# Reordering of the SP queue's loads and x-to-out copies in the conditioning phase

A Trainium2 kernel in raw Bass, reviewed for correctness before it was run.

## The reference

~~~python
import numpy as np
import jax
import jax.numpy as jnp
def _softmax(x, axis=-1):
    return jax.nn.softmax(x, axis=axis)
def _gelu(x):
    return jax.nn.gelu(x, approximate=True)
def _silu(x):
    return jax.nn.silu(x)
def _sigmoid(x):
    return jax.nn.sigmoid(x)
def _layernorm(x, axis=-1, eps=1e-05):
    m = jnp.mean(x, axis=axis, keepdims=True)
    v = jnp.var(x, axis=axis, keepdims=True)
    return (x - m) / jnp.sqrt(v + eps)
def _scatter_add(tgt, idx, src, axis=0):
    return tgt.at[idx].add(src)
def _segment_sum(src, seg, n):
    return jax.ops.segment_sum(src, seg, n)
kernel_name = 'mk_adaln_ffn_d1_seqx_r2_eb3615'
def setup_inputs(seed: int=0):
    np.random.seed(seed)
    _w = jnp.asarray
    def _rec_inputs():
        import jax
        import jax.numpy as jnp
        _rk = jax.random.key(seed)
        x = -0.0003929 + 0.9999 * jax.random.normal(jax.random.fold_in(_rk, 1), (4, 1024, 512), jnp.float32)
        _lenS = 1024 - jax.random.randint(jax.random.fold_in(_rk, 7), (4,), 0, max(1, 1024 // 4) + 1, jnp.int32)
        _lenS2 = 1024 - jax.random.randint(jax.random.fold_in(_rk, 8), (4,), 0, max(1, 1024 // 4) + 1, jnp.int32)
        itok_B_0_63 = jax.random.randint(jax.random.fold_in(_rk, 11), (4,), 0, 64, jnp.int32)
        return (x, itok_B_0_63)
    x, itok_B_0_63 = _rec_inputs()
    def _L0_cond_setup():
        import jax, jax.numpy as jnp
        import numpy as np
        NUM_CATEGORIES = 64
        INPUT_DIM = 512
        HIDDEN_DIM = 512
        B = 128
        S = 64
        key = jax.random.key(seed)
        kx, kc, kw = jax.random.split(key, 3)
        x = jax.random.normal(kx, (B, S, INPUT_DIM), dtype=jnp.float32)
        cat_ids = jax.random.randint(kc, (B,), 0, NUM_CATEGORIES, dtype=jnp.int32)
        W = 0.02 * jax.random.normal(kw, (NUM_CATEGORIES, INPUT_DIM, HIDDEN_DIM), dtype=jnp.float32)
        b = jnp.zeros((NUM_CATEGORIES, HIDDEN_DIM), dtype=jnp.float32)
        return {'x': x, 'cat_ids': cat_ids, 'W': W, 'b': b}
    _L0_cond_all = _L0_cond_setup()
    _L0_cond_in = {k: v for k, v in _L0_cond_all.items() if k in ('W', 'b')}
    del _L0_cond_all
    def _L0_ffn_setup():
        import math
        import jax, jax.numpy as jnp
        import numpy as np
        B, S, D, F, E = (8, 1024, 512, 2048, 8)
        CAPACITY_FACTOR = 1.0
        key = jax.random.key(seed)
        k1, k2, k3, k4 = jax.random.split(key, 4)
        x = jax.random.normal(k1, (B, S, D), dtype=jnp.float32)
        Wr = jax.random.normal(k2, (D, E), dtype=jnp.float32) * (1.0 / math.sqrt(D))
        W1 = jax.random.normal(k3, (E, D, F), dtype=jnp.float32) * (1.0 / math.sqrt(D))
        W2 = jax.random.normal(k4, (E, F, D), dtype=jnp.float32) * (1.0 / math.sqrt(F))
        return {'x': x, 'Wr': Wr, 'W1': W1, 'W2': W2}
    _L0_ffn_all = _L0_ffn_setup()
    _L0_ffn_in = {k: v for k, v in _L0_ffn_all.items() if k in ('Wr', 'W1', 'W2')}
    del _L0_ffn_all
    return {'x': x, 'itok_B_0_63': itok_B_0_63, 'L0_cond_W': _L0_cond_in['W'], 'L0_cond_b': _L0_cond_in['b'], 'L0_ffn_Wr': _L0_ffn_in['Wr'], 'L0_ffn_W1': _L0_ffn_in['W1'], 'L0_ffn_W2': _L0_ffn_in['W2']}
def reference(x, itok_B_0_63, L0_cond_W, L0_cond_b, L0_ffn_Wr, L0_ffn_W1, L0_ffn_W2):
    import jax
    import jax.numpy as jnp
    def _L0_cond_ref(x, cat_ids, W, b):
        import jax, jax.numpy as jnp
        import numpy as np
        NUM_CATEGORIES = 64
        INPUT_DIM = 512
        HIDDEN_DIM = 512
        B = 128
        S = 64
        selected_W = W[cat_ids]
        selected_b = b[cat_ids]
        out = jnp.einsum('bsd,bdh->bsh', x, selected_W) + selected_b[:, None, :]
        return out
    def _L0_ffn_ref(x, Wr, W1, W2):
        import math
        import jax, jax.numpy as jnp
        import numpy as np
        B, S, D, F, E = (8, 1024, 512, 2048, 8)
        CAPACITY_FACTOR = 1.0
        b, s, d = x.shape
        t = b * s
        cap = max(math.ceil(t * CAPACITY_FACTOR / E), 1)
        xf = x.reshape(t, d)
        probs = jax.nn.softmax(xf.astype(jnp.float32) @ Wr, axis=-1)
        eidx = jnp.argmax(probs, axis=-1)
        p_tok = jnp.take_along_axis(probs, eidx[:, None], axis=1)[:, 0]
        onehot = jax.nn.one_hot(eidx, E, dtype=jnp.int32)
        rank_all = jnp.cumsum(onehot, axis=0) - onehot
        rank = jnp.take_along_axis(rank_all, eidx[:, None], axis=1)[:, 0]
        keep = rank < cap
        slot = jnp.where(keep, rank, cap)
        dispatch = jnp.zeros((E, cap + 1), dtype=jnp.int32).at[eidx, slot].set(jnp.arange(t, dtype=jnp.int32))
        valid = jnp.zeros((E, cap + 1), dtype=bool).at[eidx, slot].set(keep)
        dispatch = dispatch[:, :cap]
        valid = valid[:, :cap]
        xe = xf[dispatch]
        h = jnp.maximum(jnp.einsum('ecd,edf->ecf', xe, W1), 0.0)
        ye = jnp.einsum('ecf,efd->ecd', h, W2)
        pe = p_tok[dispatch]
        ye = ye * (pe * valid.astype(ye.dtype))[:, :, None]
        y = jnp.zeros((t, d), dtype=x.dtype).at[dispatch.reshape(-1)].add(ye.reshape(E * cap, d).astype(x.dtype))
        return y.reshape(b, s, d)
    x = x + _L0_ffn_ref(_L0_cond_ref(x, itok_B_0_63, L0_cond_W, L0_cond_b), L0_ffn_Wr, L0_ffn_W1, L0_ffn_W2)
    return x
_drawn_inputs = setup_inputs
def setup_inputs(seed=0):
    import zlib
    import numpy as np
    out = dict(_drawn_inputs(seed))
    spreads = {'L0_cond_b': (0.0, 0.1)}
    factors = {}
    for name, (base, spread) in spreads.items():
        noise = np.random.default_rng([zlib.crc32(name.encode()), seed]).standard_normal(out[name].shape)
        drawn = base * np.exp(spread * noise) if base else spread * noise
        out[name] = jnp.asarray(drawn.astype(out[name].dtype))
    for name, factor in factors.items():
        out[name] = (out[name] * factor).astype(out[name].dtype)
    return out
~~~

## The kernel before

This version passed the check below.

~~~python
import concourse.bass as bass
from concourse import mybir
from contextlib import ExitStack
def moe_kernel(nc, x, x_t, cat, cond_w, cond_wt, cond_b, w_r, w_1, w_2, out, h_rows):
    f32, f32r = mybir.dt.float32, mybir.dt.float32r
    bf16, f16, u32 = mybir.dt.bfloat16, mybir.dt.float16, mybir.dt.uint32
    ALU = mybir.AluOpType
    ACTF = mybir.ActivationFunctionType
    AX = mybir.AxisListType
    P = 128
    TOKENS, D = x.shape
    E = w_r.shape[1]
    F = w_1.shape[2]
    CATS = cond_w.shape[0]
    BATCH = cat.shape[1]
    CAP = TOKENS // E
    DK = D // P
    CH = 512
    TPC = CH // P
    NCH = TOKENS // CH
    NT = TOKENS // P
    CPB = NCH // BATCH
    SB = CAP // P
    FT = F // P
    QF = CH // P
    QN = F // CH
    HI, LO = 0, 1
    ROUTE = [1, 3, 5] + [TPC * (c - 1) for c in range(3, NCH)]
    CHOOSE = [n + 1 for n in ROUTE]
    PLACE = [n + 2 for n in ROUTE]
    FILL = [n + 4 for n in ROUTE]
    PRODUCT = [0] + [ROUTE[CPB * b] - (2 if b > 1 else 1) for b in range(1, BATCH)]
    SPLIT_W = [2 * TPC * b + n for b in range(BATCH - 1) for n in (1, 3, 4, 6)]
    KEEP_FIRST, KEEP_GATHER, KEEP_BLOCK = 16, 12, 3
    SPLIT_W1 = [NT - 8, NT - 5]
    SPLIT_W2 = [NT - 4, NT - 2]
    Q = 6
    SKIP = 2 * TOKENS
    ctx = ExitStack()
    with ctx:
        def sb(name, shape, dt):
            return ctx.enter_context(nc.sbuf_tensor(name, shape, dt))
        def sem(name):
            return ctx.enter_context(nc.semaphore(name))
        stage = sb("stage", [P, 4, DK, CH], f32)
        w1s = sb("w1_split", [P, 2, 2, DK, CH], f32r)
        w2s = sb("w2_split", [P, 2, 2, DK, CH], f32r)
        xts = sb("xt_split", [P, 4, 2, DK, CH], f32r)
        hts = xts[:, 2, 0, :, :].rearrange("p (r s) c -> p r s c", r=2)
        rows = sb("rows", [P, 2, TPC, D], f32)
        b_rows = sb("b_rows", [P, BATCH, D], f32)
        select = sb("select", [P, 2, TPC, CAP], bf16)
        logits_t = sb("logits_t", [16, 2, CH], f32)
        ident = sb("ident", [P, P], f32)
        iota_c = sb("iota_c", [P, CAP], f16)
        before = sb("before", [P, P], bf16)
        ones = sb("ones", [P, P], bf16)
        wr16 = sb("wr16", [P, DK, 16], f32)
        b_col = sb("b_col", [P, BATCH, DK], f32)
        cat_sb = sb("cat_sb", [1, BATCH], mybir.dt.int32)
        m_split = sb("m_split", [P, DK, 16], f32r)
        bias16 = sb("bias16", [16, 2], f32)
        zeros = sb("zeros", [P, CH], bf16)
        first_e = sb("first_e", [P, TPC, E], f32)
        lg = sb("lg", [P, TPC, E], f32)
        top = sb("top", [P, TPC], f32)
        diff = sb("diff", [P, 2, TPC, E], f32)
        score = sb("score", [P, TPC, E], f32)
        best = sb("best", [P, TPC], f32)
        onehot = sb("onehot", [P, 2, TPC, E], bf16)
        count = sb("count", [P, 2, E], bf16)
        added = sb("added", [P, E], f32)
        expo = sb("expo", [P, 2, TPC, E], f32)
        total = sb("total", [P, TPC], f32)
        prob = sb("prob", [P, TPC], f32)
        rest = sb("rest", [P, TPC], f32)
        payload = sb("payload", [P, NT, Q], bf16)
        packed = sb("packed", [P, 2, TPC, E, Q], bf16)
        ranks = sb("ranks", [P, TPC, E], f32)
        rank = sb("rank", [P, TPC], f32)
        table = sb("table", [P, SB, E, Q], f32)
        tok_f = sb("tok_f", [P, E, SB], f32)
        hole = sb("hole", [P, E, SB], f32)
        tok_all = sb("tok_all", [P, E, SB], u32)
        put_all = sb("put_all", [P, E, SB], u32)
        p_low = sb("p_low", [P, E, SB], f32)
        p_all = sb("p_all", [P, E, SB], f32)
        p_cur = sb("p_cur", [P, SB], f32)
        y_ps = ctx.enter_context(nc.psum_tensor("y_ps", [P, SB, D], f32))
        acc_ps = ctx.enter_context(nc.psum_tensor("acc_ps", [P, 2, CH], f32))
        tp_ps = ctx.enter_context(nc.psum_tensor("tp_ps", [P, 2, CH], f32))
        cond_ps = [acc_ps[:, 0, :], acc_ps[:, 1, :], tp_ps[:, 1, :]]
        table_ps = y_ps[:, 0, 0:SB * E * Q].rearrange("p (s n) -> p s n", s=SB)
        tok_ps = y_ps[:, 1, 0:TPC * 16].rearrange("p (t s) -> p t s", t=TPC)
        rank_ps = y_ps[:, 2, 0:TPC * E]
        m_ps = y_ps[:, 3, 0:DK * E].rearrange("p (m e) -> p m e", m=DK)
        bias_ps = y_ps[0:16, 3, DK * E:DK * E + 1]
        s_cat = sem("cat_loaded")
        s_const = sem("small_loaded")
        s_wr0 = sem("wr_zeroed")
        s_brow = sem("bias_rows_loaded")
        s_x0 = [sem(f"first_xt_block{k}") for k in range(DK)]
        s_w0 = [sem(f"first_cond_block{k}") for k in range(DK)]
        s_stage = [sem(f"stage{n}_full") for n in range(4)]
        s_mask = sem("masks_made")
        s_m = sem("m_product_done")
        s_msplit = sem("m_split_done")
        s_xhi = sem("xt_hi_done")
        s_xlo = sem("xt_lo_done")
        s_whi = sem("cond_hi_done")
        s_wlo = sem("cond_lo_done")
        s_lt = sem("logits_t_done")
        s_ltc = sem("logits_t_copied")
        s_lg = sem("logits_done")
        s_diff = sem("diff_done")
        s_exp = sem("exp_done")
        s_oh = sem("onehot_done")
        s_rank = sem("rank_done")
        s_sel = sem("select_done")
        s_tab = sem("table_step_done")
        s_dve = sem("vector_chain")
        s_acc = sem("acc_full")
        s_accf = sem("acc_free")
        s_hlast = sem("last_h_stored")
        s_hst = [sem(f"h_stored{n}") for n in range(2)]
        s_keep = sem("x_copied")
        s_idx = sem("tables_ready")
        s_hhi = sem("hidden_hi_done")
        s_w1hi = sem("w1_hi_done")
        s_w1lo = sem("w1_lo_done")
        s_w2hi = sem("w2_hi_done")
        s_w2lo = sem("w2_lo_done")
        s_tp = sem("xe_transposed")
        s_xehi = sem("xe_hi_done")
        s_xelo = sem("xe_lo_done")
        s_f2 = sem("outputs_full")
        s_pcur = sem("p_cur_done")
        s_y = sem("y_ps_read")
        s_hg = [sem(f"h_gathered{n}") for n in range(SB)]
        s_rows = sem("h_rows_here")
        s_xg = sem("x_gathered")
        s_put = sem("scattered")
        A_LOADS = [BATCH, BATCH - 1, BATCH - 1, BATCH]
        w1_v = w_1.rearrange("e (k p) f -> p e k f", p=P)
        w2_v = w_2.rearrange("e (q k p) d -> p (e q) k d", p=P, k=DK)
        xt_v = x_t.rearrange("(k p) n -> p k n", p=P)
        h_v = h_rows.rearrange("(c t p) d -> p c t d", p=P, t=TPC)
        block = ctx.enter_context(nc.Block())
        @block.sync
        def _(sp):
            def load_w1(e, q, slot):
                sp.dma_start(stage[:, slot, :, :],
                             w1_v[:, bass.ds(e, 1), :, q * CH:(q + 1) * CH].rearrange("p o k f -> p (o k) f")
                             ).then_inc(s_stage[slot], 16)
            def load_w2(n, slot):
                sp.dma_start(stage[:, 2 + slot, :, :],
                             w2_v[:, bass.ds(n, 1), :, :].rearrange("p o k d -> p (o k) d")
                             ).then_inc(s_stage[2 + slot], 16)
            sp.dma_start(cat_sb[0:1, :], cat).then_inc(s_cat, 16)
            sp.wait_ge(s_cat, 16)
            cats = [sp.value_load(cat_sb[0:1, b:b + 1], min_val=0, max_val=CATS - 1) for b in range(BATCH)]
            def cond_view(b):
                return cond_w[bass.ds(cats[b], 1), :, :].rearrange("o (k p) h -> p (o k) h", p=P)
            for k in range(DK):
                sp.dma_start(stage[:, 1, k, :], cond_view(0)[:, k, :]).then_inc(s_w0[k], 16)
            for b in range(BATCH):
                if b >= 1:
                    sp.wait_ge(s_m, b)
                sp.dma_start(stage[:, 0, :, :], cond_wt[bass.ds(cats[b], 1), :, :].rearrange(
                    "o (p k) d -> p (o k) d", p=P)).then_inc(s_stage[0], 16)
                if b == 0:
                    sp.wait_ge(s_wr0, 1)
                    sp.dma_start(wr16[:, :, 0:E], w_r.rearrange("(p k) e -> p k e", p=P)).then_inc(s_const, 16)
                    for bb in range(BATCH):
                        c_b = bass.ds(cats[bb], 1)
                        sp.dma_start(b_col[:, bb, :], cond_b[c_b, :].rearrange("o (p k) -> p (o k)", p=P)
                                     ).then_inc(s_const, 16)
                        sp.dma_start(b_rows[:, bb, :], cond_b[c_b, :].to_broadcast([P, D])
                                     ).then_inc(s_brow, 16)
                else:
                    sp.wait_ge(s_xlo, DK * (CPB * b - 1))
                    sp.dma_start(stage[:, 2, :, :], xt_v[:, :, CPB * b * CH:(CPB * b + 1) * CH]
                                 ).then_inc(s_stage[2], 16)
                    sp.wait_ge(s_wlo, DK * b)
                    sp.dma_start(stage[:, 1, :, :], cond_view(b)).then_inc(s_stage[1], 16)
                    sp.wait_ge(s_xlo, DK * CPB * b)
                    sp.dma_start(stage[:, 3, :, :], xt_v[:, :, (CPB * b + 1) * CH:(CPB * b + 2) * CH]
                                 ).then_inc(s_stage[3], 16)
                n = TOKENS // BATCH
                if b >= 1:
                    sp.dma_start(out[b * n:(b + 1) * n, :], x[b * n:(b + 1) * n, :]).then_inc(s_keep, 16)
                if b == 1:
                    sp.dma_start(out[0:n, :], x[0:n, :]).then_inc(s_keep, 16)
            sp.wait_ge(s_m, BATCH)
            load_w1(0, 0, 0)
            sp.wait_ge(s_xlo, DK * (NCH - 1))
            load_w2(0, 0)
            sp.wait_ge(s_wlo, DK * BATCH)
            load_w1(0, 1, 1)
            sp.wait_ge(s_xlo, DK * NCH)
            load_w2(1, 1)
            for t in range(TPC):
                sp.wait_ge(s_accf, TPC * (NCH - 1) + t + 1)
                sp.dma_start(h_v[:, NCH - 1, t, :], rows[:, (NCH - 1) % 2, t, :]).then_inc(s_hlast, 16)
            def load_later(e, q):
                later = q + 2
                sp.wait_ge(s_w1lo, e * (2 * QN) + 2 * (q + 1))
                load_w1(e + later // QN, later % QN, q % 2)
                sp.wait_ge(s_w2lo, e * (2 * QN) + 2 * (q + 1))
                load_w2(e * QN + later, q % 2)
            with sp.Fori(0, E - 1) as e:
                for q in range(QN):
                    load_later(e, q)
            for q in range(QN - 2):
                load_later(E - 1, q)
            sp.wait_ge(s_w1lo, 2 * (E * QN - 1))
            sp.sem_inc(s_stage[0], 16)
            sp.wait_ge(s_w2lo, 2 * (E * QN - 1))
            sp.sem_inc(s_stage[2], 16)
        @block.gpsimd
        def _(pool):
            nc.gpsimd.memset(ones[:, :], 1.0).then_inc(s_mask, 1)
            nc.gpsimd.memset(zeros[:, :], 0.0).then_inc(s_mask, 1)
            nc.gpsimd.memset(wr16[:, :, :], 0.0).then_inc(s_wr0, 1)
            nc.gpsimd.memset(ident[:, :], 0.0).then_inc(s_mask, 1)
            nc.gpsimd.memset(before[:, :], 1.0).then_inc(s_mask, 1)
            nc.gpsimd.memset(payload[:, :, :], 1.0).then_inc(s_mask, 1)
            nc.gpsimd.memset(count[:, 0, :], 0.0).then_inc(s_mask, 1)
            pool.wait_ge(s_mask, 6)
            nc.gpsimd.affine_select(out=ident[:, :], in_=ident[:, :], compare_op=ALU.not_equal, fill=1.0,
                                    base=0, pattern=[[-1, P]], channel_multiplier=1).then_inc(s_mask, 1)
            nc.gpsimd.affine_select(out=before[:, :], in_=before[:, :], compare_op=ALU.is_gt, fill=0.0,
                                    base=0, pattern=[[1, P]], channel_multiplier=-1).then_inc(s_mask, 1)
            nc.gpsimd.iota(iota_c[:, :], pattern=[[1, CAP]], base=0, channel_multiplier=0,
                           allow_small_or_imprecise_dtypes=True).then_inc(s_mask, 1)
            nc.gpsimd.iota(first_e[:, :, :], pattern=[[0, TPC], [-1, E]], base=E, channel_multiplier=0,
                           allow_small_or_imprecise_dtypes=True).then_inc(s_mask, 1)
            nc.gpsimd.iota(payload[:, :, 0], pattern=[[1, NT]], base=0, channel_multiplier=0,
                           allow_small_or_imprecise_dtypes=True).then_inc(s_mask, 1)
            nc.gpsimd.iota(payload[:, :, 1], pattern=[[0, NT]], base=0, channel_multiplier=1,
                           allow_small_or_imprecise_dtypes=True).then_inc(s_mask, 1)
            for c in range(NCH - 1):
                pool.wait_ge(s_accf, TPC * (c + 1))
                pool.dma_start(h_v[:, c, :, :], rows[:, c % 2, :, :]).then_inc(s_hst[c % 2], 16)
            def gather(which, source, e, done):
                for s in range(SB):
                    pool.indirect_dma_start(
                        out=rows[:, which, s, :], out_offset=None, in_=source,
                        in_offset=bass.IndirectOffsetOnAxis(ap=tok_all[:, e, s:s + 1], axis=0),
                        bounds_check=TOKENS - 1, oob_is_err=False).then_inc(done[s], 16)
            pool.wait_ge(s_idx, 1)
            pool.wait_ge(s_hst[0], 16 * (NCH // 2))
            pool.wait_ge(s_hst[1], 16 * (NCH // 2 - 1))
            pool.wait_ge(s_hlast, 16 * TPC)
            gather(0, h_rows, 0, s_hg)
            gather(1, x, 0, [s_xg] * SB)
            pool.wait_ge(s_tp, DK)
            gather(0, h_rows, 1, s_hg)
            pool.wait_ge(s_keep, 16 * BATCH)
            for e in range(E):
                for s in range(SB):
                    pool.wait_ge(s_hg[s], 16 * min(e + 2, E))
                pool.sem_inc(s_rows, 1)
                if e + 2 < E:
                    pool.wait_ge(s_tp, DK * (e + 2))
                    gather(0, h_rows, e + 2, s_hg)
                for s in range(SB):
                    pool.wait_ge(s_y, SB * e + s + 2)
                    pool.indirect_dma_start(
                        out=out, out_offset=bass.IndirectOffsetOnAxis(ap=put_all[:, e, s:s + 1], axis=0),
                        in_=rows[:, 1, s, :], in_offset=None,
                        bounds_check=TOKENS - 1, oob_is_err=False).then_inc(s_put, 16)
                pool.wait_ge(s_put, 16 * SB * (e + 1))
                if e + 1 < E:
                    gather(1, x, e + 1, [s_xg] * SB)
        @block.scalar
        def _(act):
            def split_xt(c, k):
                if c == 0:
                    act.wait_ge(s_x0[k], 16)
                else:
                    slot = 2 + c % 2
                    act.wait_ge(s_stage[slot], 16 * ((c + 1) // 2))
                if c >= 4:
                    act.wait_ge(s_acc, TPC * (c - 3))
                nc.scalar.activation(xts[:, c % 4, HI, k, :], stage[:, 2 + c % 2, k, :], ACTF.Copy
                                     ).then_inc(s_xhi, 1)
            def split_cond(b, k):
                if b == 0:
                    act.wait_ge(s_w0[k], 16)
                else:
                    act.wait_ge(s_stage[1], 16 * b)
                if b >= 2:
                    act.wait_ge(s_acc, TPC * CPB * (b - 1))
                nc.scalar.activation(w2s[:, b % 2, HI, k, :], stage[:, 1, k, :], ACTF.Copy
                                     ).then_inc(s_whi, 1)
            def copy_logits(c):
                act.wait_ge(s_msplit, c // CPB + 1)
                act.wait_ge(s_lt, c + 1)
                if c >= 2:
                    act.wait_ge(s_lg, c - 1)
                nc.scalar.activation(logits_t[:, c % 2, :], tp_ps[0:16, 0, :], ACTF.Identity,
                                     bias=bias16[:, (c // CPB) % 2:(c // CPB) % 2 + 1]).then_inc(s_ltc, 1)
            def exps(c):
                act.wait_ge(s_diff, c + 1)
                nc.scalar.activation(expo[:, c % 2, :, :], diff[:, c % 2, :, :], ACTF.Exp).then_inc(s_exp, 1)
            def split_w1(half, stage_count, slot):
                act.wait_ge(s_stage[slot], stage_count)
                ks = slice(2 * half, 2 * half + 2)
                nc.scalar.activation(w1s[:, slot, HI, ks, :], stage[:, slot, ks, :], ACTF.Copy
                                     ).then_inc(s_w1hi, 1)
            def split_w2(half, stage_count, slot):
                act.wait_ge(s_stage[2 + slot], stage_count)
                ks = slice(2 * half, 2 * half + 2)
                nc.scalar.activation(w2s[:, slot, HI, ks, :], stage[:, 2 + slot, ks, :], ACTF.Copy
                                     ).then_inc(s_w2hi, 1)
            for k in range(DK):
                act.dma_start(stage[:, 2, k, :], xt_v[:, k, 0:CH]).then_inc(s_x0[k], 16)
            act.dma_start(stage[:, 3, :, :], xt_v[:, :, CH:2 * CH]).then_inc(s_stage[3], 16)
            for k in range(DK):
                split_xt(0, k)
                split_cond(0, k)
            for k in range(DK):
                split_xt(1, k)
            for n in range(NT):
                if n // TPC + 2 < NCH:
                    split_xt(n // TPC + 2, n % TPC)
                if n in SPLIT_W:
                    i = SPLIT_W.index(n)
                    split_cond(1 + i // DK, i % DK)
                if n in ROUTE:
                    copy_logits(ROUTE.index(n))
                if n in CHOOSE:
                    exps(CHOOSE.index(n))
                if n in SPLIT_W1:
                    split_w1(SPLIT_W1.index(n), 16 * (A_LOADS[0] + 1), 0)
                if n in SPLIT_W2:
                    split_w2(SPLIT_W2.index(n), 16 * (A_LOADS[2] + 1), 0)
            def split_xe(n, par, k, bank):
                act.wait_ge(s_tp, n + 1)
                nc.scalar.activation(xts[:, par, HI, k, :], bank, ACTF.Copy).then_inc(s_xehi, 1)
            for k in range(DK):
                split_xe(k, 0, k, y_ps[:, k, :])
            with act.Fori(0, E // 2) as pair:
                for par in range(2):
                    for j in range(FT):
                        q, m = j // QF, j % QF
                        tile = pair * (2 * FT) + par * FT + j
                        act.wait_ge(s_acc, NT + 1 + tile)
                        nc.scalar.activation(hts[:, j % 2, HI, :], acc_ps[:, j % 2, :], ACTF.Relu
                                             ).then_inc(s_hhi, 1)
                        slot = (q + 1) % 2
                        full = pair * (16 * QN) + 16 * ((par * QN + q + 1) // 2 + 1)
                        if m < 2:
                            split_w1(m, full + 16 * A_LOADS[slot], slot)
                        else:
                            split_w2(m - 2, full + 16 * A_LOADS[2 + slot], slot)
                        if FT // 2 - 2 <= j < FT // 2 - 2 + DK:
                            k = j - (FT // 2 - 2)
                            split_xe(pair * (2 * DK) + (par + 1) * DK + k, 1 - par, k, tp_ps[:, k % 2, :])
        @block.vector
        def _(dve):
            chained = [0]
            def then(ins):
                chained[0] += 1
                ins.then_inc(s_dve, 1)
                dve.wait_ge(s_dve, chained[0])
            def split_xt(c, k):
                dve.wait_ge(s_xhi, DK * c + k + 1)
                nc.vector.tensor_tensor(xts[:, c % 4, LO, k, :], stage[:, 2 + c % 2, k, :],
                                        xts[:, c % 4, HI, k, :].bitcast(f32), ALU.subtract).then_inc(s_xlo, 1)
            def split_cond(b, k):
                dve.wait_ge(s_whi, DK * b + k + 1)
                nc.vector.tensor_tensor(w2s[:, b % 2, LO, k, :], stage[:, 1, k, :],
                                        w2s[:, b % 2, HI, k, :].bitcast(f32), ALU.subtract).then_inc(s_wlo, 1)
            def split_m(b):
                dve.wait_ge(s_m, b + 1)
                then(nc.vector.tensor_copy(m_split[:, :, 0:E], m_ps))
                nc.vector.tensor_tensor(m_split[:, :, E:2 * E], m_ps, m_split[:, :, 0:E].bitcast(f32),
                                        ALU.subtract)
                if b >= 2:
                    dve.wait_ge(s_ltc, CPB * (b - 1))
                nc.vector.tensor_copy(bias16[:, b % 2:b % 2 + 1], bias_ps).then_inc(s_msplit, 1)
            def store_h(c, t):
                n = TPC * c + t
                if t == 0 and c >= 2:
                    dve.wait_ge(s_hst[c % 2], 16 * (c // 2))
                dve.wait_ge(s_acc, n + 1)
                if n == 0:
                    dve.wait_ge(s_brow, 16 * BATCH)
                nc.vector.tensor_tensor(rows[:, c % 2, t, :], cond_ps[n % 3], b_rows[:, c // CPB, :],
                                        ALU.add).then_inc(s_accf, 1)
            def wide(v):
                return v.unsqueeze(2).to_broadcast([P, TPC, E])
            def choose(c):
                par = c % 2
                dve.wait_ge(s_lg, c + 1)
                then(nc.vector.tensor_reduce(lg[:, :, :], tok_ps.rearrange("p t (s e) -> p t e s", s=2),
                                             AX.X, ALU.add))
                then(nc.vector.tensor_reduce(top[:, :], lg[:, :, :], AX.X, ALU.max))
                if c >= 2:
                    dve.wait_ge(s_exp, c - 1)
                chained[0] += 1
                nc.vector.tensor_tensor(diff[:, par, :, :], lg[:, :, :], wide(top[:, :]), ALU.subtract
                                        ).then_inc(s_diff, 1)
                chained[0] -= 1
                dve.wait_ge(s_diff, c + 1)
                then(nc.vector.scalar_tensor_tensor(score[:, :, :], diff[:, par, :, :], 0.0, first_e[:, :, :],
                                                    ALU.is_equal, ALU.mult))
                then(nc.vector.tensor_reduce(best[:, :], score[:, :, :], AX.X, ALU.max))
                then(nc.vector.tensor_tensor(onehot[:, par, :, :], score[:, :, :], wide(best[:, :]), ALU.is_equal))
                then(nc.vector.tensor_reduce(added[:, :], onehot[:, par, :, :].rearrange("p t e -> p e t"),
                                             AX.X, ALU.add))
                nc.vector.tensor_tensor(count[:, 1 - par, :], count[:, par, :], added[:, :], ALU.add
                                        ).then_inc(s_oh, 1)
            def place(c):
                par = c % 2
                tiles = slice(TPC * c, TPC * (c + 1))
                dve.wait_ge(s_exp, c + 1)
                then(nc.vector.tensor_reduce(total[:, :], expo[:, par, :, :], AX.X, ALU.add))
                then(nc.vector.reciprocal(prob[:, :], total[:, :]))
                then(nc.vector.tensor_copy(payload[:, tiles, 3], prob[:, :]))
                then(nc.vector.tensor_tensor(rest[:, :], prob[:, :], payload[:, tiles, 3], ALU.subtract))
                then(nc.vector.tensor_copy(payload[:, tiles, 4], rest[:, :]))
                then(nc.vector.tensor_tensor(payload[:, tiles, 5], rest[:, :], payload[:, tiles, 4], ALU.subtract))
                if c >= 2:
                    dve.wait_ge(s_tab, c - 1)
                nc.vector.tensor_tensor(packed[:, par, :, :, :],
                                        onehot[:, par, :, :].unsqueeze(3).to_broadcast([P, TPC, E, Q]),
                                        payload[:, tiles, :].unsqueeze(2).to_broadcast([P, TPC, E, Q]),
                                        ALU.mult)
                dve.wait_ge(s_rank, c + 1)
                then(nc.vector.tensor_tensor(ranks[:, :, :], rank_ps.rearrange("p (t e) -> p t e", t=TPC),
                                             onehot[:, par, :, :], ALU.mult))
                then(nc.vector.tensor_reduce(rank[:, :], ranks[:, :, :], AX.X, ALU.add))
                for t in range(TPC):
                    last = nc.vector.tensor_scalar(select[:, par, t, :], iota_c[:, :], rank[:, t:t + 1], None,
                                                   ALU.is_equal)
                last.then_inc(s_sel, 1)
            def split_w1(half, count, slot):
                dve.wait_ge(s_w1hi, count)
                ks = slice(2 * half, 2 * half + 2)
                nc.vector.tensor_tensor(w1s[:, slot, LO, ks, :], stage[:, slot, ks, :],
                                        w1s[:, slot, HI, ks, :].bitcast(f32), ALU.subtract).then_inc(s_w1lo, 1)
            def split_w2(half, count, slot):
                dve.wait_ge(s_w2hi, count)
                ks = slice(2 * half, 2 * half + 2)
                nc.vector.tensor_tensor(w2s[:, slot, LO, ks, :], stage[:, 2 + slot, ks, :],
                                        w2s[:, slot, HI, ks, :].bitcast(f32), ALU.subtract).then_inc(s_w2lo, 1)
            def make_tables():
                by_e = "p s e -> p e s"
                dve.wait_ge(s_tab, NCH)
                then(nc.vector.tensor_copy(table[:, :, :, :].rearrange("p s e q -> p s (e q)"),
                                           table_ps))
                then(nc.vector.scalar_tensor_tensor(tok_f[:, :, :], table[:, :, :, 0].rearrange(by_e), float(P),
                                                    table[:, :, :, 1].rearrange(by_e), ALU.mult, ALU.add))
                then(nc.vector.tensor_copy(tok_all[:, :, :], tok_f[:, :, :]))
                then(nc.vector.tensor_scalar(hole[:, :, :], table[:, :, :, 2].rearrange(by_e), -float(SKIP),
                                             float(SKIP), ALU.mult, ALU.add))
                then(nc.vector.tensor_tensor(put_all[:, :, :], tok_f[:, :, :], hole[:, :, :], ALU.add))
                then(nc.vector.tensor_tensor(p_low[:, :, :], table[:, :, :, 4].rearrange(by_e),
                                             table[:, :, :, 5].rearrange(by_e), ALU.add))
                nc.vector.tensor_tensor(p_all[:, :, :], table[:, :, :, 3].rearrange(by_e), p_low[:, :, :],
                                        ALU.add).then_inc(s_idx, 1)
            for k in range(DK):
                split_xt(0, k)
                split_cond(0, k)
            for k in range(DK):
                split_xt(1, k)
            for n in range(NT):
                store_h(n // TPC, n % TPC)
                if n == 0:
                    dve.wait_ge(s_mask, 12)
                if n in CHOOSE:
                    choose(CHOOSE.index(n))
                if n in PLACE:
                    place(PLACE.index(n))
                if n in PRODUCT:
                    split_m(PRODUCT.index(n))
                if n // TPC + 2 < NCH:
                    split_xt(n // TPC + 2, n % TPC)
                if n in SPLIT_W:
                    i = SPLIT_W.index(n)
                    split_cond(1 + i // DK, i % DK)
                if n in SPLIT_W1:
                    split_w1(SPLIT_W1.index(n), SPLIT_W1.index(n) + 1, 0)
                if n in SPLIT_W2:
                    split_w2(SPLIT_W2.index(n), SPLIT_W2.index(n) + 1, 0)
                if n == FILL[-1] + 1:
                    make_tables()
            def split_xe(n, par, k, bank):
                dve.wait_ge(s_xehi, n + 1)
                nc.vector.tensor_tensor(xts[:, par, LO, k, :], bank,
                                        xts[:, par, HI, k, :].bitcast(f32), ALU.subtract).then_inc(s_xelo, 1)
            for k in range(DK):
                split_xe(k, 0, k, y_ps[:, k, :])
            dve.wait_ge(s_idx, 1)
            dve.sem_inc(s_y, 1)
            with dve.Fori(0, E // 2) as pair:
                for par in range(2):
                    e = pair * 2 + par
                    for j in range(FT):
                        q, m = j // QF, j % QF
                        tile = pair * (2 * FT) + par * FT + j
                        dve.wait_ge(s_hhi, tile + 1)
                        nc.vector.scalar_tensor_tensor(hts[:, j % 2, LO, :], acc_ps[:, j % 2, :], 0.0,
                                                       hts[:, j % 2, HI, :].bitcast(f32), ALU.max, ALU.subtract
                                                       ).then_inc(s_accf, 1)
                        slot = (q + 1) % 2
                        halves = pair * (4 * QN) + 2 * (par * QN + q + 1)
                        if m < 2:
                            split_w1(m, halves + m + 1, slot)
                        else:
                            split_w2(m - 2, halves + m - 1, slot)
                        if FT // 2 - 2 <= j < FT // 2 - 2 + DK:
                            k = j - (FT // 2 - 2)
                            split_xe(pair * (2 * DK) + (par + 1) * DK + k, 1 - par, k, tp_ps[:, k % 2, :])
                    dve.wait_ge(s_y, e * SB + 1)
                    nc.vector.tensor_copy(p_cur[:, :], p_all[:, bass.ds(e, 1), :].rearrange("p o s -> p (o s)")
                                          ).then_inc(s_pcur, 1)
                    dve.wait_ge(s_pcur, e + 1)
                    dve.wait_ge(s_xg, e * 64 + 64)
                    for s in range(SB):
                        dve.wait_ge(s_f2, e * SB + s + 1)
                        nc.vector.scalar_tensor_tensor(rows[:, 1, s, :], y_ps[:, s, :], p_cur[:, s:s + 1],
                                                       rows[:, 1, s, :], ALU.mult, ALU.add).then_inc(s_y, 1)
        @block.tensor
        def _(pe):
            PARTS = ((HI, HI), (HI, LO), (LO, HI))
            def m_product(b):
                pe.wait_ge(s_stage[0], 16 * (b + 1))
                if b == 0:
                    pe.wait_ge(s_const, 16 * (BATCH + 1))
                else:
                    pe.wait_ge(s_msplit, b)
                for m in range(DK):
                    for k in range(DK):
                        nc.tensor.matmul(m_ps[:, m, :], stage[:, 0, k, m * P:(m + 1) * P], wr16[:, k, 0:E],
                                         start=(k == 0), stop=(k == DK - 1))
                for k in range(DK):
                    last = nc.tensor.matmul(bias_ps, wr16[:, k, :], b_col[:, b, k:k + 1],
                                            start=(k == 0), stop=(k == DK - 1))
                last.then_inc(s_m, 1)
            def route(c):
                pe.wait_ge(s_msplit, c // CPB + 1)
                pe.wait_ge(s_xlo, DK * (c + 1))
                if c >= 1:
                    pe.wait_ge(s_ltc, c)
                for k in range(DK):
                    for part in (HI, LO):
                        last = nc.tensor.matmul(tp_ps[0:16, 0, :], m_split[:, k, :], xts[:, c % 4, part, k, :],
                                                start=(k == 0 and part == HI), stop=(k == DK - 1 and part == LO))
                last.then_inc(s_lt, 1)
            def by_token(c):
                pe.wait_ge(s_ltc, c + 1)
                if c >= 1:
                    pe.wait_ge(s_oh, c)
                for t in range(TPC):
                    last = nc.tensor.transpose(tok_ps[:, t, :], logits_t[:, c % 2, t * P:(t + 1) * P],
                                               ident[0:16, 0:16])
                last.then_inc(s_lg, 1)
            def rank_of(c):
                pe.wait_ge(s_oh, c + 1)
                if c >= 1:
                    pe.wait_ge(s_sel, c)
                nc.tensor.matmul(rank_ps, before[:, :], onehot[:, c % 2, :, :].rearrange("p t e -> p (t e)"),
                                 start=True, stop=False)
                for t in range(TPC - 1):
                    later = TPC - 1 - t
                    nc.tensor.matmul(rank_ps[:, (t + 1) * E:], ones[:, :],
                                     onehot[:, c % 2, t:t + 1, :].to_broadcast([P, later, E]),
                                     start=False, stop=False)
                nc.tensor.matmul(rank_ps, ones[:, :],
                                 count[:, c % 2, :].unsqueeze(1).to_broadcast([P, TPC, E]),
                                 start=False, stop=True).then_inc(s_rank, 1)
            def fill_table(c):
                pe.wait_ge(s_sel, c + 1)
                for t in range(TPC):
                    for s in range(SB):
                        last = nc.tensor.matmul(table_ps[:, s, :], select[:, c % 2, t, s * P:(s + 1) * P],
                                                packed[:, c % 2, t, :, :].rearrange("p e q -> p (e q)"),
                                                start=False, stop=(c, t, s) == (NCH - 1, TPC - 1, SB - 1))
                last.then_inc(s_tab, 1)
            def open_table():
                nc.tensor.matmul(table_ps.rearrange("p s n -> p (s n)"), ones[:, :], zeros[:, 0:SB * E * Q],
                                 start=True, stop=False)
            def cond_tile(c, t):
                n = TPC * c + t
                if t == 0 and n > 0:
                    pe.wait_ge(s_xlo, DK * (c + 1))
                    pe.wait_ge(s_wlo, DK * (c // CPB + 1))
                if n >= 3:
                    pe.wait_ge(s_accf, n - 2)
                for k in range(DK):
                    if n == 0:
                        pe.wait_ge(s_wlo, k + 1)
                    for a, w in PARTS:
                        last = nc.tensor.matmul(cond_ps[n % 3], xts[:, c % 4, a, k, t * P:(t + 1) * P],
                                                w2s[:, (c // CPB) % 2, w, k, :],
                                                start=(k == 0 and (a, w) == (HI, HI)),
                                                stop=(k == DK - 1 and (a, w) == (LO, HI)))
                last.then_inc(s_acc, 1)
            def keep_warm(times):
                for _ in range(times):
                    nc.tensor.matmul(acc_ps[:, 1, :], ones[:, :], zeros[:, :], start=True, stop=True)
            pe.wait_ge(s_mask, 2)
            keep_warm(KEEP_FIRST)
            for n in range(NT):
                cond_tile(n // TPC, n % TPC)
                if n == 0:
                    pe.wait_ge(s_mask, 12)
                    open_table()
                if n in FILL:
                    fill_table(FILL.index(n))
                if n in PRODUCT:
                    m_product(PRODUCT.index(n))
                if n in ROUTE:
                    route(ROUTE.index(n))
                if n in CHOOSE:
                    by_token(CHOOSE.index(n))
                if n in PLACE:
                    rank_of(PLACE.index(n))
            def transpose_block(bank, s, k):
                return nc.tensor.transpose(bank[:, s * P:(s + 1) * P], rows[:, 0, s, k * P:(k + 1) * P], ident[:, :])
            pe.wait_ge(s_accf, NT)
            keep_warm(KEEP_GATHER)
            for s in range(SB):
                pe.wait_ge(s_hg[s], 16)
                for k in range(DK):
                    last = transpose_block(y_ps[:, k, :], s, k)
                    if s == SB - 1:
                        last.then_inc(s_tp, 1)
                if s < SB - 1:
                    keep_warm(KEEP_BLOCK)
            with pe.Fori(0, E // 2) as pair:
                for par in range(2):
                    def second(j):
                        slot, kk = (j // QF) % 2, j % QF
                        tile = pair * (2 * FT) + par * FT + j
                        if kk == 0:
                            pe.wait_ge(s_w2lo, pair * (4 * QN) + 2 * (par * QN + j // QF + 1))
                        if j == 0:
                            pe.wait_ge(s_y, pair * (2 * SB) + par * SB + 1)
                        pe.wait_ge(s_accf, NT + 1 + tile)
                        for s in range(SB):
                            for a, w in PARTS:
                                last = nc.tensor.matmul(y_ps[:, s, :], hts[:, j % 2, a, s * P:(s + 1) * P],
                                                        w2s[:, slot, w, kk, :],
                                                        start=(j == 0 and (a, w) == (HI, HI)),
                                                        stop=(j == FT - 1 and (a, w) == (LO, HI)))
                            if j == FT - 1:
                                last.then_inc(s_f2, 1)
                    for j in range(FT):
                        slot, jj = (j // QF) % 2, j % QF
                        tile = pair * (2 * FT) + par * FT + j
                        if jj == 0:
                            pe.wait_ge(s_w1lo, pair * (4 * QN) + 2 * (par * QN + j // QF + 1))
                        pe.wait_ge(s_accf, NT - 1 + tile)
                        for k in range(DK):
                            if j == 0:
                                pe.wait_ge(s_xelo, pair * (2 * DK) + par * DK + k + 1)
                            for w, a in PARTS:
                                last = nc.tensor.matmul(acc_ps[:, j % 2, :], w1s[:, slot, w, k, jj * P:(jj + 1) * P],
                                                        xts[:, par, a, k, :],
                                                        start=(k == 0 and (w, a) == (HI, HI)),
                                                        stop=(k == DK - 1 and (w, a) == (LO, HI)))
                        last.then_inc(s_acc, 1)
                        if FT // 2 - 2 <= j < FT // 2 - 2 + DK:
                            k = j - (FT // 2 - 2)
                            if k == 0:
                                pe.wait_ge(s_rows, pair * 2 + par + 1)
                            pe.wait_ge(s_xelo, pair * (2 * DK) + (par + 1) * DK + k - 1)
                            for s in range(SB):
                                last = transpose_block(tp_ps[:, k % 2, :], s, k)
                            last.then_inc(s_tp, 1)
                        if j >= 1:
                            second(j - 1)
                    second(FT - 1)
def kernel(**inputs):
    import numpy as np
    import concourse.bacc as bacc
    from concourse.bass_utils import run_bass_kernel_spmd
    x = np.ascontiguousarray(inputs["x"])
    batch, seq, width = x.shape
    x = x.reshape(batch * seq, width)
    arrays = {
        "x": x,
        "x_t": np.ascontiguousarray(x.T),
        "cat": np.ascontiguousarray(inputs["itok_B_0_63"]).reshape(1, batch),
        "cond_w": np.ascontiguousarray(inputs["L0_cond_W"]),
        "cond_wt": np.ascontiguousarray(np.transpose(inputs["L0_cond_W"], (0, 2, 1))),
        "cond_b": np.ascontiguousarray(inputs["L0_cond_b"]),
        "w_r": np.ascontiguousarray(inputs["L0_ffn_Wr"]),
        "w_1": np.ascontiguousarray(inputs["L0_ffn_W1"]),
        "w_2": np.ascontiguousarray(inputs["L0_ffn_W2"]),
    }
    nc = bacc.Bacc("TRN2", target_bir_lowering=False, num_devices=1)
    args = [nc.dram_tensor(n, a.shape, mybir.dt.from_np(a.dtype), kind="ExternalInput").ap()
            for n, a in arrays.items()]
    out = nc.dram_tensor("out", x.shape, mybir.dt.float32, kind="ExternalOutput").ap()
    h_rows = nc.dram_tensor("h_rows", x.shape, mybir.dt.float32).ap()
    moe_kernel(nc, *args, out, h_rows)
    r = run_bass_kernel_spmd(nc, [arrays], core_ids=[0])
    return r.results[0]["out"].reshape(batch, seq, width)
~~~

## The change

The SP program of the conditioning phase is rewritten around three helpers, `load_cond_wt`, `load_xt` and `copy_x`. For each later batch it requests the next token chunk and condition matrix first. The transposed condition matrix, which is needed only by the later small product, follows them. The bulk copy of the first quarter of `x` into `out` moves behind the first expert weight loads, so that it no longer competes with the loads that feed the tensor engine.

~~~diff
--- before.py
+++ after.py
@@ -162,44 +162,44 @@
             def cond_view(b):
                 return cond_w[bass.ds(cats[b], 1), :, :].rearrange("o (k p) h -> p (o k) h", p=P)
             for k in range(DK):
                 sp.dma_start(stage[:, 1, k, :], cond_view(0)[:, k, :]).then_inc(s_w0[k], 16)
-            for b in range(BATCH):
-                if b >= 1:
-                    sp.wait_ge(s_m, b)
+            def load_cond_wt(b):
                 sp.dma_start(stage[:, 0, :, :], cond_wt[bass.ds(cats[b], 1), :, :].rearrange(
                     "o (p k) d -> p (o k) d", p=P)).then_inc(s_stage[0], 16)
-                if b == 0:
-                    sp.wait_ge(s_wr0, 1)
-                    sp.dma_start(wr16[:, :, 0:E], w_r.rearrange("(p k) e -> p k e", p=P)).then_inc(s_const, 16)
-                    for bb in range(BATCH):
-                        c_b = bass.ds(cats[bb], 1)
-                        sp.dma_start(b_col[:, bb, :], cond_b[c_b, :].rearrange("o (p k) -> p (o k)", p=P)
-                                     ).then_inc(s_const, 16)
-                        sp.dma_start(b_rows[:, bb, :], cond_b[c_b, :].to_broadcast([P, D])
-                                     ).then_inc(s_brow, 16)
-                else:
-                    sp.wait_ge(s_xlo, DK * (CPB * b - 1))
-                    sp.dma_start(stage[:, 2, :, :], xt_v[:, :, CPB * b * CH:(CPB * b + 1) * CH]
-                                 ).then_inc(s_stage[2], 16)
-                    sp.wait_ge(s_wlo, DK * b)
-                    sp.dma_start(stage[:, 1, :, :], cond_view(b)).then_inc(s_stage[1], 16)
-                    sp.wait_ge(s_xlo, DK * CPB * b)
-                    sp.dma_start(stage[:, 3, :, :], xt_v[:, :, (CPB * b + 1) * CH:(CPB * b + 2) * CH]
-                                 ).then_inc(s_stage[3], 16)
+            def load_xt(c):
+                sp.dma_start(stage[:, 2 + c % 2, :, :], xt_v[:, :, c * CH:(c + 1) * CH]
+                             ).then_inc(s_stage[2 + c % 2], 16)
+            def copy_x(b):
                 n = TOKENS // BATCH
-                if b >= 1:
-                    sp.dma_start(out[b * n:(b + 1) * n, :], x[b * n:(b + 1) * n, :]).then_inc(s_keep, 16)
-                if b == 1:
-                    sp.dma_start(out[0:n, :], x[0:n, :]).then_inc(s_keep, 16)
+                sp.dma_start(out[b * n:(b + 1) * n, :], x[b * n:(b + 1) * n, :]).then_inc(s_keep, 16)
+            load_cond_wt(0)
+            sp.wait_ge(s_wr0, 1)
+            sp.dma_start(wr16[:, :, 0:E], w_r.rearrange("(p k) e -> p k e", p=P)).then_inc(s_const, 16)
+            for b in range(BATCH):
+                c_b = bass.ds(cats[b], 1)
+                sp.dma_start(b_col[:, b, :], cond_b[c_b, :].rearrange("o (p k) -> p (o k)", p=P)
+                             ).then_inc(s_const, 16)
+                sp.dma_start(b_rows[:, b, :], cond_b[c_b, :].to_broadcast([P, D])).then_inc(s_brow, 16)
+            for b in range(1, BATCH):
+                sp.wait_ge(s_xlo, DK * (CPB * b - 1))
+                load_xt(CPB * b)
+                sp.wait_ge(s_wlo, DK * b)
+                sp.dma_start(stage[:, 1, :, :], cond_view(b)).then_inc(s_stage[1], 16)
+                sp.wait_ge(s_m, b)
+                load_cond_wt(b)
+                sp.wait_ge(s_xlo, DK * CPB * b)
+                load_xt(CPB * b + 1)
+                copy_x(b)
             sp.wait_ge(s_m, BATCH)
             load_w1(0, 0, 0)
             sp.wait_ge(s_xlo, DK * (NCH - 1))
             load_w2(0, 0)
             sp.wait_ge(s_wlo, DK * BATCH)
             load_w1(0, 1, 1)
             sp.wait_ge(s_xlo, DK * NCH)
             load_w2(1, 1)
+            copy_x(0)
             for t in range(TPC):
                 sp.wait_ge(s_accf, TPC * (NCH - 1) + t + 1)
                 sp.dma_start(h_v[:, NCH - 1, t, :], rows[:, (NCH - 1) % 2, t, :]).then_inc(s_hlast, 16)
             def load_later(e, q):
~~~

## The check

The check is the build for the chip, then a run in the instruction-level simulator with its race detector on. The run must end, and the outputs must be finite and agree with the reference within bounds. The ways it can end:

A. it passes
B. a data race: two accesses to the same memory (SBUF, PSUM or DRAM) that nothing orders, a PSUM bank conflict among them
C. a semaphore race: a wait that different increments can meet, or an increment or clear that is not ordered with a wait and can change what the wait sees
D. deadlock or hang: instructions wait on each other for ever, whether the build finds the cycle, the simulator stops, or the run times out
E. NaN or inf turns up in an output or on the way
F. wrong values: finite, but they differ from the reference by more than the check allows
G. a read of memory that was never written or still holds another tile's data, or an access out of bounds
H. the build refuses the kernel: no space, an operand or instruction that the hardware rules do not allow, or a check of the builder such as low-precision accumulation
I. the chip stops the program with an error

## The review, before the run

Only SP's issue order changes, so there are three risks. A moved wait may close a cycle. A stage slot may be overwritten early. Another engine may have relied on an ordering that the old `sp.wait_ge(s_m, b)` gave it indirectly.

**Constants.** NCH=8, NT=32, DK=4, CPB=2, PRODUCT=[0,4,10,18], SPLIT_W=[1,3,4,6,9,11,12,14,17,19,20,22].

**Deadlock, trip by trip.** The place that deserves the least trust is `load_cond_wt(b)`, which now also stands behind `sp.wait_ge(s_wlo, DK * b)`.
- b=1: `s_xlo`≥4 and `s_wlo`≥4 come from the splits before the vector tile loop. `s_m`≥1 comes from `m_product(0)` at PE n=0, whose inputs are issued in the preamble. `s_xlo`≥8 also comes before the tile loop.
- b=2: `s_xlo`≥12 is met at vector n=3 and `s_wlo`≥8 at n=6. `s_m`≥2 is met at PE n=4, and `s_xlo`≥16 at vector n=7. The loads are first needed later: chunk 4 at scalar n=8, cond 2 at n=9, `cond_wt(2)` at PE n=10, chunk 5 at scalar n=12.
- b=3: `s_xlo`≥20 is met at n=11, `s_wlo`≥12 at n=14, `s_m`≥3 at PE n=10, `s_xlo`≥24 at n=15. First needs are chunk 6 at n=16, cond 3 at n=17, `cond_wt(3)` at PE n=18 and chunk 7 at n=20.

Every wait is met by work at a smaller tile number than the first need of the load behind it, so no cycle closes. The vector chain up to n=14 needs `route(4)` at PE n=12 and `split_m(2)`. Both rest on `cond_wt(2)`, which was issued one trip earlier.

**Stage reuse.**
- Slot 2 or 3: `load_xt(c)` waits for `s_xlo` ≥ DK*(c-1), so the vector subtract of chunk c-2 is done. That subtract followed the scalar read through `s_xhi`.
- Slot 1: `s_wlo` ≥ DK*b covers both reads of cond b-1.
- Slot 0: `s_m` ≥ b still stands directly before `load_cond_wt(b)`.

**Semaphore counts.** `load_xt` increments `s_stage[2 + c % 2]`. Slot 2 receives chunks 2, 4, 6 (16, 32, 48). Slot 3 receives chunk 1 from the ACT queue, then 3, 5, 7 (up to 64). This matches `16 * ((c + 1) // 2)` and `A_LOADS = [4, 3, 3, 4]`. The DMA page of the Trainium skill says that a shared semaphore with two DMAs in flight can pass a wait early. Here each stage semaphore has only one load in flight. `s_const` (80), `s_brow` (64) and `s_keep` (64) are waited for at their full totals.

**Lost indirect ordering.** The chunk 2b and cond b loads no longer stand behind `sp.wait_ge(s_m, b)`, the wait for `m_product(b-1)`. That product reads stage 0, `wr16` and `b_col`, and writes y_ps bank 3; neither load touches those.
- Scalar writes to `xts` for c≥4 have their own `s_acc` ≥ 4*(c-3). `route(c-4)` runs at PE n=1, 3, 5, 8, each before the tile that meets that count (n=3, 7, 11, 15).
- `w2s` slot reuse is covered by `s_acc` ≥ TPC*CPB*(b-1).
- `m_split` rewrites wait on `s_m`, after the last route that reads the old matrix.
- `logits_t`, `tp_ps` and `bias16` use `s_lg`, `s_ltc` and `s_msplit`.

None of these passes through SP.

**PSUM.** The bank waits on `s_accf`, `s_ltc`, `s_oh`, `s_sel` and `s_msplit` are untouched, so no new engine overlap on a bank arises.

**The copy to `out`.** `copy_x(1)` to `copy_x(3)` and the final `copy_x(0)` cover all four disjoint quarters. `pool.wait_ge(s_keep, 16 * BATCH)` still precedes every scatter. `copy_x(0)` waits for nothing that stands behind the pool engine's `s_keep` wait, and the last `h_rows` stores behind it need only `s_accf`. It may delay those stores, but `s_hlast` protects the gathers.

**Build and values.** The access patterns are unchanged, `cats` stays live as before, and the helper parameters do not clash. `wr16` is still loaded after `s_wr0`. Arithmetic and accumulation order are identical.

Chances: A 95%, B 1.5%, C 0.5%, D 1.5%, E 0.2%, F 0.5%, G 0.3%, H 0.4%, I 0.1%.

Forecast: A

## The result

The version passed the check.

## Which parts matter

Each of these was run through the same check:

- the change without its part at lines 202 to 202 (from `for t in range(TPC):`) of the kernel before: deadlocked ("DeadlockException: Deadlock detected! / simulate(): machine quiescent with 7 timeline(s) still parked — deadlock: /   core 0 I-1745: parked on SemWait { wait: SyncWait { sync_type: semaphore, id: 146, ant_name: Some("xe_hi_done"), wait_mode: sem_ge_reg, wait_value: None, wait_reg: Some("DVE_tmp_1742") }, receive_overhead_ns: 7 }")

## Why

The first place in the edit to check, and the one that a run isolates, is the first quarter of the `x`-to-`out` copy. The old loop issued it under `if b == 1:`. The new code issues it as `copy_x(0)`, just before `for t in range(TPC):`. It matters because `pool.wait_ge(s_keep, 16 * BATCH)` asks for 64, and `copy_x(1)` to `copy_x(3)` supply only 48.

The run with a part left out shows this. Without the insertion at that line the kernel deadlocked, and the printed waiter is Vector on `xe_hi_done`, with its count in a register. Only the `split_xe` waits inside the `Fori` have such a count, because the ones before the loop are constants.

The code gives the path:
- Pool first gathers for experts 0 and 1, then stops at its `s_keep` wait with 48. The statement behind it, `pool.sem_inc(s_rows, 1)`, is never reached.
- PE enters the expert loop. In the first pair and first half, at j = 6 (FT is 16), it finishes that tile's matmuls and then meets `pe.wait_ge(s_rows, pair * 2 + par + 1)`, which needs 1. The transposes behind that wait never run, so `s_tp` stays at 4.
- Scalar, at its own j = 6, calls `split_xe` with n = 4 and waits for `s_tp` ≥ 5.
- Vector, at its j = 6, waits for `s_xehi` ≥ 5. That increment comes from the stopped Scalar instruction.

The message prints one of seven parked timelines and no value, so the trip is read from the code.

With `copy_x(0)` in place the total is 64. SP reaches it after `s_xlo` ≥ 32 and `s_wlo` ≥ 16. Both are met in Vector's conditioning loop, at n = 23 and n = 22, and nothing there waits for Pool's `s_keep`. The four copies write disjoint quarters, and every scatter stands behind the full count.

The second place is `load_cond_wt(b)`, which now follows `sp.wait_ge(s_wlo, DK * b)`. For b = 2 that wait needs 8, met by Vector at n = 6. Vector must first pass `split_m(1)` at n = 4, which needs `m_product(1)` and so `load_cond_wt(1)`. SP issued that load in trip b = 1, behind waits met before or at tile 0. Had `load_cond_wt(1)` slipped behind the next trip's `s_wlo` wait, SP would wait for Vector at n = 6 while Vector waited at n = 4 for the load behind SP. That would deadlock (not run).

The third place is stage reuse.
- `sp.wait_ge(s_m, b)` still stands directly before `load_cond_wt(b)`, so the product of batch b - 1 has finished reading slot 0. If that wait had been lost in the move, the load for b = 1 could overwrite weights that PE was reading (not run); for b = 2 and 3 the `s_wlo` wait before it is met only after Vector has passed `split_m(b - 1)`, which itself waits for that product.
- `load_xt(c)` follows `s_xlo` ≥ DK * (c - 1) in both calls: 2b - 1 for chunk 2b, and 2b for chunk 2b + 1. That is exactly the completed splits through chunk c - 2, the previous user of the slot. A threshold one chunk lower would allow an early overwrite (not run).
- `s_wlo` ≥ DK * b covers both reads of the previous condition matrix in slot 1.

Load counts per slot are unchanged, so `A_LOADS = [BATCH, BATCH - 1, BATCH - 1, BATCH]` still offsets the expert waits correctly.

The passing run covers the version as a whole. No run isolates the reordered waits, and nothing shown says whether the new order is faster.

## On a chip

The pass leaves open whether putting the first quarter's copy behind the first expert loads helps or delays the last `h_rows` stores: the Trainium skill's DMA page says that transfers from all issuing engines interleave on the same 16 DMA engines, and no chip timing is shown. Four copies share `s_keep`; by the same page an intermediate count would not say which data has landed, but the code waits only for the full 64.

## The review in hindsight

The forecast was right. The step that decided it was counting, for each trip, the tile that meets each SP wait against the tile that first needs the load behind it, together with "`s_const` (80), `s_brow` (64) and `s_keep` (64) are waited for at their full totals."

The part-out run bears on the second step: with one of the four copies missing the kernel deadlocks. The review noted that all four quarters are covered and that the scatter wait precedes every scatter. It treated this mainly as protection of `out`, and did not say that the same wait also holds back `s_rows` and so the expert loop from its first j = 6 on.

It named `load_cond_wt(b)` as the place deserving least trust. No run tests that place alone.

## What to carry to other kernels

When a transfer is moved out of a loop, recount its semaphore's total against every wait on it; here one missing copy left 48 against 64 and stopped engines that never touch that semaphore. Follow what stands behind the starved wait, because the deadlock message may name an engine several steps away. When loads and waits are reordered on an in-order queue, compare the point that meets each wait with the first need of everything issued behind it.
